# A change to a kernel

A Trainium2 kernel in raw Bass. Each change is traced through the code before it is run; then its result is given, and at the end why.

## The inputs

From the reference program:

~~~python
kernel_name = 'mk_adj_seq_d4_adj_r2_c84df9'
~~~

The reference program's inputs, by name, type and shape:

~~~text
x: float32 [8, 1024, 256]
adj: float32 [8, 1024, 1024]
L0_gnn_fc_w: float32 [256, 256]
L0_gnn_fc_b: float32 [256]
L0_gnn_q_w: float32 [1, 256]
L0_gnn_q_b: float32 [1]
L0_gnn_k_w: float32 [1, 256]
L0_gnn_k_b: float32 [1]
L1_gnn_Wq: float32 [256, 256]
L1_gnn_bq: float32 [256]
L1_gnn_Wk: float32 [256, 256]
L1_gnn_bk: float32 [256]
L1_gnn_Wc: float32 [256, 256]
L1_gnn_gamma: float32 [256]
L1_gnn_beta: float32 [256]
L2_gnn_Wq: float32 [256, 256]
L2_gnn_bq: float32 [256]
L2_gnn_Wk: float32 [256, 256]
L2_gnn_bk: float32 [256]
L2_gnn_Wv: float32 [256, 256]
L2_gnn_bv: float32 [256]
L2_gnn_Wo: float32 [256, 256]
L2_gnn_bo: float32 [256]
L2_gnn_gamma: float32 [256]
L2_gnn_beta: float32 [256]
L3_gnn_Wq: float32 [256, 256]
L3_gnn_bq: float32 [256]
L3_gnn_Wk: float32 [256, 256]
L3_gnn_bk: float32 [256]
L3_gnn_Wv: float32 [256, 256]
L3_gnn_bv: float32 [256]
L3_gnn_Wo: float32 [256, 256]
L3_gnn_bo: float32 [256]
L3_gnn_g1: float32 [256]
L3_gnn_b1: float32 [256]
L3_gnn_g2: float32 [256]
L3_gnn_b2: float32 [256]
L3_gnn_Wf1: float32 [256, 1024]
L3_gnn_bf1: float32 [1024]
L3_gnn_Wf2: float32 [1024, 256]
L3_gnn_bf2: float32 [256]
~~~

## The kernel

This version passes the check below. Parts that the changes do not touch are left out, as marked.

~~~python
from contextlib import ExitStack
import concourse.bass as bass
from concourse import mybir
F32 = mybir.dt.float32
BF16 = mybir.dt.bfloat16
ACT = mybir.ActivationFunctionType
ALU = mybir.AluOpType
AX = mybir.AxisListType
P = 128
N = 1024
D = 256
T = N // P
C = D // P
HALF = 512
H = 8
DK = D // H
FF = 4 * D
F = FF // P
AUG = 3 * DK + 1
LAG = 3
RING = 4
POOL_TILES = (0, 2, 3, 5, 7)
DVE_TILES = tuple(t for t in range(T) if t not in POOL_TILES)
EARLY_EXPS = (1, 2, 5, 6)
EARLY_MASKS = (3, 4, 6, 7)
EPS = 1e-5
AUG_DMAS = 6
AUG_COUNT = 16 * 2 * AUG_DMAS
LOWEST = -3.0e38
LINEAR = [
# ... lines 31 to 40 left out
PART_UNITS = [(0, 0, 0), (0, 1, 0), (0, 0, 1), (0, 1, 1), (1, 0, 0), (1, 0, 1), (1, 1, 0), (1, 1, 1)]
UPPER = ("proj0", "q2.1", "k2.1", "v2", "q3.1", "k3.1", "v3")
UNITS = [(name, i, owners[i % len(owners)]) for name, units, owners in LINEAR for i in units]
PLACE = {(name, i): at for at, (name, i, _) in enumerate(UNITS)}
N_LIN = len(UNITS)
N_ACT = sum(o == "A" for _, _, o in UNITS)
N_DVE = N_LIN - N_ACT
LIN_BANKS = 4
def bank_of(name, i):
    return PLACE[(name, i)] % LIN_BANKS + (LIN_BANKS if name in UPPER else 0)
CONSTS = 8
NORM_ORDER = [(0, 0, 0), (0, 1, 0), (0, 2, 0), (0, 0, 1), (0, 1, 1), (0, 3, 0), (0, 2, 1), (0, 3, 1),
              *((1, i, 1) for i in range(4))]
SCALED_AFTER = {(1, 0): 0, (2, 0): 1, (0, 1): 2, (2, 1): 3}
NORMS = T + len(NORM_ORDER)
DVE_STEPS = 127
DVE_STEPS_START = 10
def emptied_before(name, i):
    at = PLACE[(name, i)]
    a = sum(o == "A" for _, _, o in UNITS[:at])
    return a, at - a
def build(nc, a, out):
    B = out.shape[0]
    with ExitStack() as ctx:
        def sb(name, shape, dt=F32):
            return ctx.enter_context(nc.sbuf_tensor(name, shape, dt))
        def sem(name):
            return ctx.enter_context(nc.semaphore(name))
        ps = ctx.enter_context(nc.psum_tensor("ps", [P, 8, HALF], F32))
        flat = ps[:, :, :].rearrange("p b n -> p (b n)")
        x_in = sb("x_in", [P, T, D])
        y = sb("y", [P, T, D])
        y_t = sb("y_t", [P, C, N])
        o_t = y_t
        values = sb("values", [P, T, D])
        x_hat = values
        mask = sb("mask", [P, T, N])
        sums_t = sb("sums_t", [P, C, N])
        region_q = sb("region_q", [P, 4096])
        region_k = sb("region_k", [P, 4096])
        region_p = sb("region_p", [P, 4096])
        q_aug = region_q[:, :].bitcast(BF16).rearrange("p (h n) -> p h n", h=H)
        k_aug = region_k[:, :].bitcast(BF16).rearrange("p (h n) -> p h n", h=H)
        probs = region_p[:, :].rearrange("p (r n) -> p r n", r=RING)
        parts = [region_p[:, 0:2 * N].bitcast(BF16).rearrange("p (s n) -> p s n", s=4),
                 sums_t[:, :, :].rearrange("p c n -> p (c n)").bitcast(BF16).rearrange("p (s n) -> p s n", s=4)]
        mask_exp = sb("mask_exp", [P, 2, N])
        values0 = sb("values0", [P, T, D])
        key_row = sb("key_row", [P, N])
        q_t = region_q[:, 0:C * N].rearrange("p (c n) -> p c n", c=C)
        scores = region_p[:, 0:3 * N].rearrange("p (r n) -> p r n", r=3)
        x_t = region_q[:, 0:C * N].rearrange("p (c n) -> p c n", c=C)
        slack = sums_t
        probs_t = region_k[:, 0:2 * N].rearrange("p (r t q) -> p r t q", r=2, t=T)
        hidden = [region_q[:, :].rearrange("p (f n) -> p f n", f=4),
                  region_k[:, :].rearrange("p (f n) -> p f n", f=4)]
        fcw = region_q[:, 0:C * D].rearrange("p (c n) -> p c n", c=C)
        bias_rep = region_q[:, 1024:1024 + 3 * C * P].rearrange("p (s c n) -> p s c n", s=3, c=C)
        v_head = [sb(f"v_head{i}", [P, T, 2 * DK]) for i in range(2)]
        o_raw = [sb(f"o_raw{i}", [P, HALF]) for i in range(2)]
        row_max = [sb(f"row_max{i}", [P, T]) for i in range(2)]
        row_max_bf = [sb(f"row_max_bf{i}", [P, T], BF16) for i in range(2)]
        max_rows = [sb(f"max_rows{i}", [T, P], BF16) for i in range(2)]
        w = {n: sb(f"w_{n}", [P, C, D + (n == "fc")]) for n in
             ("fc", "q1", "k1", "c1", "q2", "k2", "v2", "o2", "q3", "k3", "v3", "o3")}
# ... lines 106 to 124 left out
        ones = sb("ones", [P, P])
# ... lines 126 to 149 left out
        const_made = sem("const_made")
# ... lines 151 to 160 left out
        act_emptied = sem("act_emptied")
# ... lines 162 to 184 left out
        max_cast = sem("max_cast")
        rows_done = sem("rows_done")
        rows_taken = sem("rows_taken")
        max_row_in = [sem(f"max_row_in{i}") for i in range(2)]
        st_done = sem("st_done")
        exp_done = sem("exp_done")
        masked_dve = sem("masked_dve")
        masked_pool = sem("masked_pool")
        v_ready = sem("v_ready")
        pv_done = sem("pv_done")
        o_out = sem("o_out")
        o_moved = [sem(f"o_moved{i}") for i in range(2)]
        inverted = sem("inverted")
        o_normal = sem("o_normal")
        residual = sem("residual")
        passed = sem("passed")
# ... lines 201 to 209 left out
        ff2_emptied = sem("ff2_emptied")
        stored = sem("stored")
        per_graph = [(x_loaded, 16), (ones_loaded, 16), (lin_done, PLACE[("x_t", 0)]),
                     (act_emptied, emptied_before("x_t", 0)[0]), (x_biased, 1), (dve_emptied, N_DVE),
                     (dve_step, DVE_STEPS - DVE_STEPS_START), (hi_ready, 8 * C), (nat_done, 2 * H * T),
                     (max_done, 2 * H * T), (st_done, 2 * H * 2 * T), (exp_done, 2 * H * 2 * T),
                     (masked_dve, 2 * H * len(DVE_TILES)), (masked_pool, 2 * H * len(POOL_TILES)),
                     (pv_done, 2 * H * T), (o_normal, 6), (inverted, 4), (residual, 3), (ff2_done, 4), (ff2_emptied, 4), (stored, 64)]
        per_graph += [(s, 32) for s in mask_loaded] + [(s, AUG_COUNT) for s in aug_loaded]
        per_graph += [(s, 16 * H) for s in max_row_in] + [(s, 64 * H) for s in o_moved]
        per_graph += [(s, T) for s in (pen_ready, mask_used, s_done, slack_done, leaky_done, t_dve, y_ready, g_ready,
                                       e_ready, g3_ready)]
        per_graph += [(s, 2 * T) for s in (s_ready, p_ready, t_done, t_act, av_done, av_taken, normal)]
        per_graph += [(s, 2 * H) for s in (max_cast, rows_done, rows_taken, v_ready, o_out)]
        per_graph += [(normal_y, 4), (scaled, 4), (shifted, 4), (power_done, len(NORM_ORDER))]
        per_graph += [(s, NORMS) for s in (stats_ready, var_ready, rstd_ready)]
        def norm_count(b, layer, i, k):
            return b * NORMS + T + NORM_ORDER.index((layer, i, k)) + 1
        def att(b, layer, h, per, c):
            pair, k = h
            return (b * (2 * H) + pair * 2) * per + (layer * H + k) * per + c
        FIRST = (0, 0)
        def ahead(head, n=1):
            pair, k = head
            return pair, k + n
        def rows_moved(b, layer, h, i):
            return att(b, layer, h, 32, -32 * i)
        def max_rows_in(b, layer, h, i):
            return att(b, layer, h, 8, -8 * i)
        def number(head):
            pair, k = head
            return pair * 2 + k
        def times(b, per):
            return b[0] * per + b[1] * per if isinstance(b, tuple) else b * per
        def wait_lin(eng, b, name, i):
            eng.wait_ge(lin_done, times(b, N_LIN) + PLACE[(name, i)] + 1)
        def wait_emptied(eng, b, name, i):
            na, nd = emptied_before(name, i)
            if UNITS[PLACE[(name, i)]][2] == "A":
                eng.wait_ge(act_emptied, times(b, N_ACT) + na + 1)
            else:
                eng.wait_ge(dve_emptied, times(b, N_DVE) + nd + 1)
        def wait_all_emptied(eng, b, name, n):
            na, nd = emptied_before(name, n - 1)
            last_a = UNITS[PLACE[(name, n - 1)]][2] == "A"
            eng.wait_ge(act_emptied, times(b, N_ACT) + na + last_a)
            eng.wait_ge(dve_emptied, times(b, N_DVE) + nd + (not last_a))
        setup_dmas, weight_dmas = [], []
        block = ctx.enter_context(nc.Block())
        @block.sync
        def _(sp):
            def load(dst, src, first=False):
                sp.dma_start(dst, src).then_inc(setup_in if first else weights_in, 16)
                (setup_dmas if first else weight_dmas).append(1)
            def tiled(name):
                return a[name].rearrange("(c p) n -> p c n", p=P)
            def load_row(key, name, first=False):
                load(rows[key][:, :], a[name].rearrange("(a n) -> a n", a=1).broadcast_to([P, D]), first)
            def load_x(at):
                sp.dma_start(x_in[:, :, :], a["x"][at].rearrange("(t p) d -> p t d", p=P)).then_inc(x_loaded, 16)
            def load_adjacency(at, t):
                sp.dma_start(mask[:, t, :], a["adj"][at, t * P:(t + 1) * P, :]).then_inc(mask_loaded[t], 16)
# ... lines 272 to 300 left out
            def graph(b, last):
# ... lines 302 to 307 left out
                for layer in range(2):
                    def max_row(h):
                        if h >= 2:
                            sp.wait_ge(max_row_in[h % 2], max_rows_in(b, layer, (0, h), h % 2))
                            sp.sem_inc(passed, 1)
                        sp.wait_ge(rows_taken, att(b, layer, (0, h), 1, 1))
                        sp.dma_start(q_aug[AUG - 1:AUG, h, :], max_rows[h % 2][:, :]).then_inc(max_row_in[h % 2], 16)
                    for g in range(C):
                        wait_emptied(sp, b, "k" + "23"[layer] + "." + str(g), 1)
                        q_high, q_low, k_high, k_low = (parts[g][:, s, :] for s in range(4))
                        for j in range(4):
                            for aug, stack in ((q_aug, (q_high, q_low, q_high)), (k_aug, (k_high, k_high, k_low))):
                                for r, part in enumerate(stack):
                                    sp.dma_start(aug[r * DK:(r + 1) * DK, 4 * g + j, :],
                                                 part[j * DK:(j + 1) * DK, :]).then_inc(aug_loaded[4 * g + j], 16)
                            if (g, j) == (1, 0):
                                max_row(0)
# ... lines 325 to 328 left out
                    for h in range(H):
                        if h + 2 < H:
                            max_row(h + 2)
                        sp.wait_ge(o_out, att(b, layer, (0, h), 1, 1))
                        r, g = DK * (h % 4), h // 4
                        for c in range(2):
                            cut = slice(c * HALF, (c + 1) * HALF)
                            for dst, at in ((o_t, 2 * DK * c), (sums_t, 2 * DK * c + DK)):
                                sp.dma_start(dst[r:r + DK, g, cut], o_raw[h % 2][at:at + DK, :])\
                                  .then_inc(o_moved[h % 2], 16)
                if not last:
                    for t in range(T):
                        load_adjacency(b, t)
                for g in range(4):
# ... lines 343 to 350 left out
        def _(pe):
            pe.wait_ge(setup_in, 16 * len(setup_dmas))
            for c in range(C):
                for o in range(C):
# ... lines 355 to 371 left out
            def turn(name, i, group):
                bank = free_bank(name, i)
                for j in range(4):
                    t = 4 * (i // 2) + j
                    last = nc.tensor.transpose(ps[:, bank, j * P:(j + 1) * P],
                                               group[:, t, (i % 2) * P:(i % 2 + 1) * P], ident[:, :])
                last.then_inc(lin_done, 1)
            def free_bank(name, i):
                bank = bank_of(name, i)
                for before, j, _ in reversed(UNITS[:PLACE[(name, i)]]):
                    if bank_of(before, j) == bank:
                        wait_emptied(pe, graph[0], before, j)
                        return bank
                pe.wait_ge(act_emptied, times(graph[0], N_ACT))
                pe.wait_ge(dve_emptied, times(graph[0], N_DVE))
                return bank
            def nodes_by(name, i, lhs, rhs, tiles):
                bank = 4 + i if name == "ff2" else free_bank(name, i)
                for j in range(2):
                    t = 2 * i + j
                    for c in range(tiles):
                        last = nc.tensor.matmul(ps[:, bank, j * D:(j + 1) * D], lhs(c, t), rhs[:, c, :],
                                                start=(c == 0), stop=(c == tiles - 1))
                last.then_inc(ff2_done if name == "ff2" else lin_done, 1)
            def features_by(name, i, weight, half, m):
                bank = free_bank(name, i)
                for c in range(C):
                    last = nc.tensor.matmul(ps[:, bank, :], weight[:, c, m * P:(m + 1) * P],
                                            y_t[:, c, half * HALF:(half + 1) * HALF],
                                            start=(c == 0), stop=(c == C - 1))
                last.then_inc(lin_done, 1)
            def output_products(b, layer, name):
                def product(i, j, c):
                    return nc.tensor.matmul(ps[:, bank_of(name, i), j * D:(j + 1) * D], y_tile(c, 2 * i + j),
                                            w[name][:, c, :], start=(c == 0), stop=(c == C - 1))
# ... lines 407 to 416 left out
            def y_tile(c, t):
                return y_t[:, c, t * P:(t + 1) * P]
# ... lines 419 to 439 left out
            def head(b, layer, h, i, scores_two_ahead, first=False):
                for t in range(T):
                    rows_now = t == 2 and (scores_two_ahead or i == 0)
                    if rows_now:
                        pe.wait_ge(exp_done, att(b, layer, h, 2 * T, 2 * t))
                        rows_of_maxima(b, layer, ahead(h), 1 - i)
                    if scores_two_ahead:
                        scores_for_maximum(b, layer, ahead(h, 2), t)
                    if t == 0:
                        pe.wait_ge(max_row_in[i], max_rows_in(b, layer, ahead(h, 2), i))
                    for c in range(2):
                        if c == 1 and rows_now:
                            pe.wait_ge(rows_taken, att(b, layer, ahead(h), 1, 1))
                        if c == 1 and first and t == 0:
                            pe.wait_ge(rows_taken, att(b, layer, h, 1, 1))
                        pe.wait_ge(exp_done, att(b, layer, h, 2 * T, 2 * t + c - 1))
                        for m in range(2):
                            last = nc.tensor.matmul(ps[64 * m:64 * m + 64, 4 + c, :],
                                                    k_aug[0:AUG, number(h), t * P + 64 * m:t * P + 64 * m + 64],
                                                    q_aug[0:AUG, number(h), c * HALF:(c + 1) * HALF],
                                                    start=True, stop=True)
                        last.then_inc(st_done, 1)
                    if t >= LAG:
                        with_values(b, layer, h, i, t - LAG)
                    elif not first:
                        with_values(b, layer, ahead(h, -1), 1 - i, T - LAG + t)
            def scores_for_maximum(b, layer, h, t, wait=True):
                if wait:
                    pe.wait_ge(max_done, att(b, layer, h, T, t - 1))
                for c in range(2):
                    for m in range(2):
                        last = nc.tensor.matmul(ps[64 * m:64 * m + 64, 2 * (t % 2) + c, :],
                                                q_aug[0:AUG - 1, number(h), t * P + 64 * m:t * P + 64 * m + 64],
                                                k_aug[0:AUG - 1, number(h), c * HALF:(c + 1) * HALF],
                                                start=True, stop=True)
                last.then_inc(nat_done, 1)
            def rows_of_maxima(b, layer, h, i):
                pe.wait_ge(max_cast, att(b, layer, h, 1, 1))
                nc.tensor.transpose(ps[0:T, 5, 0:P // 2].bitcast(BF16), row_max_bf[i][:, :],
                                    ident_bf[:, :]).then_inc(rows_done, 1)
            def with_values(b, layer, h, i, t):
                if t in DVE_TILES:
                    pe.wait_ge(masked_dve, att(b, layer, h, len(DVE_TILES), DVE_TILES.index(t) + 1))
                else:
                    pe.wait_ge(masked_pool, att(b, layer, h, len(POOL_TILES), POOL_TILES.index(t) + 1))
                if t == 0:
                    pe.wait_ge(v_ready, att(b, layer, h, 1, 1))
                    pe.wait_ge(o_out, att(b, layer, h, 1, -1))
                for c in range(2):
                    last = nc.tensor.matmul(ps[64 * c:64 * c + 64, 6 + i, :], v_head[i][:, t, :],
                                            probs[:, t % RING, c * HALF:(c + 1) * HALF],
                                            start=(t == 0), stop=(t == T - 1))
                last.then_inc(pv_done, 1)
            def head_loaded(b, layer, h):
                pe.wait_ge(aug_loaded[h], b * AUG_COUNT + 16 * AUG_DMAS * (layer + 1))
            def heads(b, layer, v):
                head_loaded(b, layer, 0)
                for t in range(T):
                    scores_for_maximum(b, layer, FIRST, t, t >= 2)
                    if t % 2:
                        nodes_by(v, t // 2, y_tile, w[v], C)
                head_loaded(b, layer, 1)
                for t in range(T):
                    if t == 2:
                        wait_all_emptied(pe, b, v, 4)
                        rows_of_maxima(b, layer, FIRST, 0)
                    scores_for_maximum(b, layer, ahead(FIRST), t)
                pe.wait_ge(ones_loaded, b * 16 + 16)
                for h in range(2, 4):
                    head_loaded(b, layer, h)
                for h in range(2):
                    head(b, layer, (0, h), h, True, h == 0)
                for h in range(4, H):
                    head_loaded(b, layer, h)
                pe.sem_inc(passed, 1)
                for pair in range(1, H // 2 - 1):
                    for i in range(2):
                        head(b, layer, (pair, i), i, True)
                for h in range(H - 2, H):
                    head(b, layer, (0, h), h % 2, False)
                for t in range(T - LAG, T):
                    with_values(b, layer, (0, H - 1), 1, t)
            graph = [0]
            def next_keys(b):
                graph[0] = b
                pe.wait_ge(x_loaded, b * 16 + 32)
                for i in range(4):
                    turn("x_t", i, x_in)
                wait_all_emptied(pe, b, "x_t", 4)
                for i in range(2):
                    bank = free_bank("key0", i)
                    for c in range(C):
                        last = nc.tensor.matmul(ps[:, bank, :], key_w[:, c, :], x_t[:, c, i * HALF:(i + 1) * HALF],
                                                start=(c == 0), stop=(c == C - 1))
                    last.then_inc(lin_done, 1)
            def next_values(b):
                for t in range(T):
                    bank = free_bank("proj0", t)
                    for c in range(C):
                        last = nc.tensor.matmul(ps[:, bank, 0:D + 1], x_t[:, c, t * P:(t + 1) * P], w["fc"][:, c, :],
                                                start=(c == 0), stop=(c == C - 1))
                    last.then_inc(lin_done, 1)
# ... lines 542 to 632 left out
        def _(act):
            def empty_copy(b, name, i, dst):
                wait_lin(act, b, name, i)
                nc.scalar.copy(dst, ps[:, bank_of(name, i), :]).then_inc(act_emptied, 1)
            def empty(b, name, i, dst, func=ACT.Identity, bias=0.0, scale=1.0):
                wait_lin(act, b, name, i)
                nc.scalar.activation(dst, ps[:, bank_of(name, i), :], func, bias=bias,
                                     scale=scale).then_inc(act_emptied, 1)
            def empty_turn(b, name, half):
                dst = y_t[:, 0, half * HALF:(half + 1) * HALF]
                if name == "y2_t":
                    empty_copy(b, name, 2 * half, dst)
                else:
                    k = {"y3_t": "1", "h_t": "2"}[name]
                    empty(b, name, 2 * half, dst, bias=cols["b" + k][:, 0:1], scale=cols["g" + k][:, 0:1])
            def copy_probs(b, layer, t):
                base = b * 2 * T + layer * T
                act.wait_ge(t_done, base + t + 1)
                act.wait_ge(av_done, base + (t - 1 if t >= 2 else 0))
                n = 1 if layer else 2
                nc.scalar.copy(probs_t[:, t % 2, 0:4 * n, :].rearrange("p t q -> p (t q)"),
                               flat[:, 4 * HALF:(4 + n) * HALF]).then_inc(t_act, 1)
            def adjacency_exp(b, t):
                if t >= 2:
                    act.wait_ge(g3_ready, b * T + t - 1)
                nc.scalar.activation(mask_exp[:, t % 2, :], mask[:, t, :], ACT.Exp, bias=minus_ones[:, 0:1],
                                     scale=2.0).then_inc(e_ready, 1)
            def head(b, layer, h, i, first=False, final=False, exps=()):
                for t in range(T):
                    if t == 2 and not final:
                        take_rows(b, layer, ahead(h), 1 - i)
                    for c in range(2):
                        act.wait_ge(st_done, att(b, layer, h, 2 * T, 2 * t + c + 1))
                        if c == 0:
                            act.wait_ge(pv_done, att(b, layer, h, T, t - RING + 1))
                        nc.scalar.activation(probs[:, t % RING, c * HALF:(c + 1) * HALF], ps[:, 4 + c, :], ACT.Exp,
                                             scale=DK ** -0.5).then_inc(exp_done, 1)
                    if t == LAG and not first:
                        take_sums(b, layer, ahead(h, -1), 1 - i)
                    if t in exps:
                        adjacency_exp(b, exps.index(t))
            def take_rows(b, layer, h, i):
                act.wait_ge(rows_done, att(b, layer, h, 1, 1))
                act.wait_ge(max_row_in[i], max_rows_in(b, layer, h, i))
                nc.scalar.copy(max_rows[i][:, :], ps[0:T, 5, 0:P // 2].bitcast(BF16)).then_inc(rows_taken, 1)
            def take_sums(b, layer, h, i):
                act.wait_ge(pv_done, att(b, layer, h, T, T))
                act.wait_ge(o_moved[i], rows_moved(b, layer, h, i))
                nc.scalar.copy(o_raw[i][:, :], ps[:, 6 + i, :]).then_inc(o_out, 1)
            act.wait_ge(const_made, CONSTS)
            def slack_of(b, t):
                act.wait_ge(s_ready, times(b, 2 * T) + t + 1)
                nc.scalar.activation(slack[:, t % 2, :], scores[:, t % 3, :], ACT.Identity,
                                     bias=slack_q[:, t:t + 1], scale=0.01).then_inc(slack_done, 1)
            def exp_of(b, t):
                act.wait_ge(leaky_done, times(b, T) + t + 1)
                nc.scalar.activation(scores[:, t % 3, :], scores[:, t % 3, :], ACT.Exp,
                                     bias=neg_top[:, t:t + 1], accum_out=denom[:, t:t + 1]).then_inc(p_ready, 1)
            def layer0_start(b):
                for t in range(2):
                    slack_of(b, t)
                exp_of(b, 0)
                slack_of(b, 2)
            def layer0(b):
                for t in range(T):
                    copy_probs(b, 0, t)
                    if t + 1 < T:
                        exp_of(b, t + 1)
                    if t + 3 < T:
                        slack_of(b, t + 3)
            def next_keys(b):
                for i in range(4):
                    empty_copy(b, "x_t", i, x_t[:, i % 2, i // 2 * HALF:(i // 2 + 1) * HALF])
                for i in range(2):
                    empty(b, "key0", i, key_row[:, i * HALF:(i + 1) * HALF], bias=qk_const[:, 1:2])
            def next_values(b, tiles):
                for t in tiles:
                    wait_lin(act, b, "proj0", t)
                    bank = bank_of("proj0", t)
                    nc.scalar.copy(values0[:, t, :], ps[:, bank, 0:D])
                    nc.scalar.activation(q_n[:, t:t + 1], ps[:, bank, D:D + 1], ACT.Identity,
                                         bias=qk_const[:, 0:1]).then_inc(act_emptied, 1)
            def whole(b, final):
# ... lines 716 to 722 left out
                for t in range(T + 1):
                    if t < T:
                        act.wait_ge(s_ready, b * 2 * T + T + t + 1)
                        s = scores[:, t % 3, :]
                        nc.scalar.activation(s, s, ACT.Exp, bias=neg_top[:, t:t + 1], scale=D ** -0.5,
# ... lines 728 to 730 left out
                for layer in range(2):
# ... lines 732 to 734 left out
                    for u, (g, q_or_k, half) in enumerate(PART_UNITS):
                        if u == 2:
                            empty_turn(b, "y" + n + "_t", 1)
                        name = "qk"[q_or_k] + n
                        wait_lin(act, b, f"{name}.{g}", half)
                        nc.scalar.activation(parts[g][:, 2 * q_or_k, half * HALF:(half + 1) * HALF],
                                             ps[:, bank_of(f"{name}.{g}", half), :], ACT.Identity,
                                             bias=cols["b" + name][:, g:g + 1]).then_inc(hi_ready, 1)
                    for i in range(4):
                        empty_copy(b, "v" + n, i, values[:, 2 * i:2 * i + 2, :].rearrange("p t d -> p (t d)"))
                    take_rows(b, layer, FIRST, 0)
                    for h in range(2):
                        head(b, layer, (0, h), h, h == 0)
                    with act.Fori(1, H // 2 - 1) as pair:
                        for i in range(2):
                            head(b, layer, (pair, i), i)
# ... lines 751 to 759 left out
                    for place, (at, i, k) in enumerate(NORM_ORDER):
                        if at == layer:
                            act.wait_ge(rstd_ready, norm_count(b, layer, i, k))
                            for t in (2 * i, 2 * i + 1):
                                last = nc.scalar.activation((y, x_hat)[k][:, t, :], y[:, t, :], ACT.Identity,
# ... lines 765 to 792 left out
        def _(dve):
# ... lines 794 to 797 left out
            def then(ins):
                steps[0] += 1
                ins.then_inc(dve_step, 1)
                dve.wait_ge(dve_step, body[0] * DVE_STEPS + steps[0])
            def row(name, n):
                return rows[name][:, :].rearrange("p (a d) -> p a d", a=1).broadcast_to([P, n, D])
            def unit(name, i):
                wait_lin(dve, graph[0], name, i)
                return ps[:, bank_of(name, i), :]
            def empty_turn(name, half):
                dst = y_t[:, 1, half * HALF:(half + 1) * HALF]
                if name == "y2_t":
                    nc.vector.tensor_copy(dst, unit(name, 2 * half + 1)).then_inc(dve_emptied, 1)
                else:
                    k = {"y3_t": "1", "h_t": "2"}[name]
                    nc.vector.tensor_scalar(dst, unit(name, 2 * half + 1), cols["g" + k][:, 1:2],
                                            cols["b" + k][:, 1:2], ALU.mult, ALU.add).then_inc(dve_emptied, 1)
            def copy_probs(b, t):
                base = b * 2 * T + T
                dve.wait_ge(t_done, base + t + 1)
                dve.wait_ge(av_done, base + (t - 1 if t >= 2 else 0))
                nc.vector.tensor_copy(probs_t[:, t % 2, 4:8, :].rearrange("p t q -> p (t q)"), ps[:, 5, :])\
                  .then_inc(t_dve, 1)
            def variances(tiles, negate=False):
# ... lines 822 to 833 left out
                nc.vector.tensor_scalar(var_eps[:, tiles[0]:tiles[-1] + 1], mean_var[:, tiles[0]:tiles[-1] + 1, 1],
                                        EPS, None, ALU.add).then_inc(var_ready, 1)
            def normalize(tiles, dst, behind):
                dve.wait_ge(rstd_ready, graph[0] * NORMS + norms[0] - behind + 1)
                for t in tiles:
                    last = nc.vector.tensor_scalar(dst[:, t, :], y[:, t, :], mean_var[:, t, 0:1], rstd[:, t:t + 1],
                                                   ALU.subtract, ALU.mult)
                then(last)
            def heads_moved(b, layer, g):
                for i in range(2):
                    dve.wait_ge(o_moved[i], rows_moved(b, layer, (0, 4 * g + 4 + i), i))
            def invert_sums(g, cut):
                return nc.vector.reciprocal(sums_t[:, g, cut], sums_t[:, g, cut])
            def make_mask3(b, t):
                dve.wait_ge(e_ready, b * T + t + 1)
                if t in DVE_TILES:
                    dve.wait_ge(masked_dve, att(b, 0, (0, H - 1), len(DVE_TILES), DVE_TILES.index(t) + 1))
                else:
                    dve.wait_ge(masked_pool, att(b, 0, (0, H - 1), len(POOL_TILES), POOL_TILES.index(t) + 1))
                nc.vector.scalar_tensor_tensor(mask[:, t, :], mask[:, t, :], 1.0 / 3.0, mask_exp[:, t % 2, :],
                                               ALU.add, ALU.mult).then_inc(g3_ready, 1)
            def head(b, layer, h, i, maxima_two_ahead, spare=None):
                for t in range(T):
                    if maxima_two_ahead:
                        maximum(b, layer, ahead(h, 2), i, t)
                    if t in DVE_TILES:
                        dve.wait_ge(exp_done, att(b, layer, h, 2 * T, 2 * t + 2))
                        p = probs[:, t % RING, :]
                        nc.vector.tensor_tensor(p, p, mask[:, t, :], ALU.mult).then_inc(masked_dve, 1)
                    if spare is not None:
                        spare(t)
                if maxima_two_ahead:
                    cast_maxima(b, layer, ahead(h, 2), i)
            def maximum(b, layer, h, i, t):
                dve.wait_ge(nat_done, att(b, layer, h, T, t + 1))
                nc.vector.tensor_reduce(row_max[i][:, t:t + 1], flat[:, (t % 2) * N:(t % 2 + 1) * N], AX.X, ALU.max)\
                  .then_inc(max_done, 1)
            def cast_maxima(b, layer, h, i):
                dve.wait_ge(max_done, att(b, layer, h, T, T))
                nc.vector.tensor_copy(row_max_bf[i][:, :], row_max[i][:, :]).then_inc(max_cast, 1)
            nc.vector.memset(ones[:, :], 1.0).then_inc(setup_dve, 1)
            nc.vector.memset(minus_one[:, :], -1.0).then_inc(const_made, 1)
            for i in range(2):
                last = nc.vector.memset(v_head[i][:, :, :], 1.0)
            last.then_inc(const_made, 1)
            nc.vector.memset(minus_ones[:, :], -1.0).then_inc(const_made, 1)
            nc.vector.memset(minus_half[:, :], -0.5).then_inc(const_made, 1)
            dve.wait_ge(setup_dve, 1)
            dve.wait_ge(setup_in, 16 * len(setup_dmas))
            for i, key in enumerate(("fc_b", "bv2", "bv3")):
                for c in range(C):
# ... lines 885 to 894 left out
            for i, key in enumerate(("bo2", "bo3")):
                nc.vector.tensor_tensor(rows[key][:, :], rows[key][:, :], ps[:, 4 + i, 0:D], ALU.add)\
                  .then_inc(const_made, 1)
            dve.wait_ge(const_made, CONSTS)
            def masked_top(b, t):
                s = scores[:, t % 3, :]
                dve.wait_ge(pen_ready, times(b, T) + t + 1)
                dve.sem_inc(passed, 1)
                then(nc.vector.tensor_tensor_reduce(s, s, key_row[:, :], 1.0, LOWEST, ALU.add, ALU.max,
                                                    top[:, t:t + 1]))
                then(nc.vector.tensor_scalar(top2[:, t:t + 1], top[:, t:t + 1], q_n[:, t:t + 1], None, ALU.add))
                then(nc.vector.scalar_tensor_tensor(top[:, t:t + 1], top2[:, t:t + 1], 0.01, top2[:, t:t + 1],
                                                    ALU.mult, ALU.max))
                nc.vector.tensor_scalar(neg_top[:, t:t + 1], top[:, t:t + 1], -1.0, None, ALU.mult)\
                  .then_inc(s_ready, 1)
            def leaky(b, t):
                s = scores[:, t % 3, :]
                dve.wait_ge(slack_done, times(b, T) + t + 1)
                nc.vector.scalar_tensor_tensor(s, s, q_n[:, t:t + 1], slack[:, t % 2, :], ALU.add, ALU.max)\
                  .then_inc(leaky_done, 1)
# ... lines 915 to 929 left out
            def start(b, before):
                wait_all_emptied(dve, before, "proj0", T)
                then(nc.vector.tensor_scalar(slack_q[:, :], q_n[:, :], 0.01, None, ALU.mult))
                masked_top(b, 0)
                masked_top(b, 1)
                leaky(b, 0)
                masked_top(b, 2)
# ... lines 937 to 1018 left out
                    def invert_quarter(t):
                        if t % 2:
                            quarter = invert_sums(0, slice(t // 2 * D, (t // 2 + 1) * D))
                            if t == T - 1:
                                then(quarter)
                    def make_early_mask(t):
                        if t in EARLY_MASKS:
                            make_mask3(b, EARLY_MASKS.index(t))
# ... lines 1027 to 1067 left out
            assert steps[0] == DVE_STEPS, steps[0]
            dve.wait_ge(weights_in, 16 * len(weight_dmas))
            for f in range(C):
                nc.vector.tensor_scalar(bk1_rep[:, f, :], ones[:, :], cols["bk1"][:, f:f + 1], None, ALU.mult)\
# ... lines 1072 to 1083 left out
        def _(pool):
            for s, per in per_graph:
                pool.sem_inc(s, per)
            nc.gpsimd.memset(ident[:, :], 0.0).then_inc(ident_made, 1)
            nc.gpsimd.memset(ident_bf[:, :], 0.0).then_inc(ident_made, 1)
            pool.wait_ge(ident_made, 2)
            for m in (ident, ident_bf):
                nc.gpsimd.affine_select(out=m[:, :], in_=m[:, :], compare_op=ALU.not_equal, fill=1.0, base=0,
                                        pattern=[[-1, P]], channel_multiplier=1).then_inc(const_made, 1)
            def copy_values(b, layer, h, i):
                pool.wait_ge(pv_done, att(b, layer, h, T, -T))
                pool.sem_inc(passed, 1)
                nc.gpsimd.tensor_copy(v_head[i][:, :, 0:DK], values[:, :, bass.ds(number(h) * DK, DK)]).then_inc(v_ready, 1)
            def head(b, layer, h, i, last=False):
                for t in POOL_TILES:
                    pool.wait_ge(exp_done, att(b, layer, h, 2 * T, 2 * t + 2))
                    p = probs[:, t % RING, :]
                    nc.gpsimd.tensor_tensor(p, p, mask[:, t, :], ALU.mult).then_inc(masked_pool, 1)
                    if t == POOL_TILES[1] and not last:
                        copy_values(b, layer, ahead(h), 1 - i)
            pool.wait_ge(const_made, CONSTS)
            norms = [0]
            def inverse_deviation(b, tiles):
                norms[0] += 1
                pool.wait_ge(var_ready, b * NORMS + norms[0])
                cut = slice(tiles[0], tiles[-1] + 1)
                power = nc.gpsimd.tensor_tensor(rstd[:, cut], var_eps[:, cut], minus_half[:, cut], ALU.pow)
                if norms[0] <= T:
                    power.then_inc(rstd_ready, 1)
                else:
                    power.then_inc(power_done, 1)
                    pool.wait_ge(power_done, b * len(NORM_ORDER) + norms[0] - T)
                    nc.gpsimd.tensor_tensor(shift[:, cut], neg_mean[:, cut], rstd[:, cut], ALU.mult)\
                      .then_inc(rstd_ready, 1)
            def penalties(b, tiles):
                for t in tiles:
                    pool.wait_ge(mask_loaded[t], times(b, 32) + 16)
                    if t >= 3:
                        pool.wait_ge(t_done, times(b, 2 * T) + t - 2)
                    elif t == 0:
                        pool.wait_ge(pv_done, times(b, 2 * H * T))
                    pool.sem_inc(passed, 1)
                    nc.gpsimd.tensor_scalar(scores[:, t % 3, :], mask[:, t, :], -1.0, 1e9, ALU.add, ALU.mult)\
                      .then_inc(pen_ready, 1)
            def add_bias(b, before):
                wait_lin(pool, before, "x_t", 3)
                nc.gpsimd.tensor_tensor(x_in[:, :, :], x_in[:, :, :],
                                        rows["fc_b"][:, :].rearrange("p (a d) -> p a d", a=1)
                                        .broadcast_to([P, T, D]), ALU.add).then_inc(x_biased, 1)
            def whole(b, final):
                norms[0] = 0
                penalties(b, range(3, T))
                for t in range(T):
                    inverse_deviation(b, range(t, t + 1))
                for layer in range(2):
                    wait_all_emptied(pool, b, ("v2", "v3")[layer], 4)
                    copy_values(b, layer, FIRST, 0)
                    nc.gpsimd.tensor_tensor(y[:, :, :], y[:, :, :],
                                            rows[("bo2", "bo3")[layer]][:, :].rearrange("p (a d) -> p a d", a=1)
                                            .broadcast_to([P, T, D]), ALU.add).then_inc(residual, 1)
                    if layer == 0:
                        pool.wait_ge(g_ready, b * T + T)
                    for h in range(2):
                        head(b, layer, (0, h), h)
                    with pool.Fori(1, H // 2 - 1) as pair:
                        for i in range(2):
                            head(b, layer, (pair, i), i)
                    for h in range(H - 2, H):
                        head(b, layer, (0, h), h % 2, h == H - 1)
                    for half in range(2):
                        pool.wait_ge(inverted, b * 4 + layer * 2 + half + 1)
                        cut = slice(half * HALF, (half + 1) * HALF)
                        nc.gpsimd.tensor_tensor(o_t[:, 1, cut], o_t[:, 1, cut], sums_t[:, 1, cut], ALU.mult)\
                          .then_inc(o_normal, 1)
                    for at, i, k in NORM_ORDER:
                        if at == layer:
                            inverse_deviation(b, range(2 * i, 2 * i + 2))
                            if layer == 0 and (i, k) in SCALED_AFTER:
                                u = SCALED_AFTER[(i, k)]
                                part = y[:, 2 * u:2 * u + 2, :]
                                pool.wait_ge(scaled, b * 4 + u + 1)
                                nc.gpsimd.tensor_tensor(part, part,
                                                        rows["beta2"][:, :].rearrange("p (a d) -> p a d", a=1)
                                                        .broadcast_to([P, 2, D]), ALU.add).then_inc(shifted, 1)
                pool.wait_ge(normal, b * 2 * T + 2 * T)
                nc.gpsimd.tensor_tensor(y[:, :, :], y[:, :, :],
                                        rows["bf2"][:, :].rearrange("p (a d) -> p a d", a=1)
                                        .broadcast_to([P, T, D]), ALU.add).then_inc(residual, 1)
                if not final:
                    penalties((b, 1), range(3))
                    add_bias((b, 1), b)
            penalties(1, range(3))
            add_bias(1, 0)
            pool.wait_ge(weights_in, 16 * len(weight_dmas))
            with pool.Fori(1, B) as b:
                whole(b, False)
            whole(B, True)
LAYOUTS = {"L0_fc_wT": "L0_gnn_fc_w", "L2_WqT": "L2_gnn_Wq", "L2_WkT": "L2_gnn_Wk", "L2_WvT": "L2_gnn_Wv",
           "L2_WoT": "L2_gnn_Wo", "L1_WqT": "L1_gnn_Wq", "L1_WkT": "L1_gnn_Wk"}
COLUMNS = ("L0_gnn_q_w", "L0_gnn_k_w", "L0_gnn_fc_b", "L1_gnn_bq", "L1_gnn_bk", "L2_gnn_bq", "L2_gnn_bk", "L2_gnn_bv",
           "L3_gnn_bq", "L3_gnn_bk", "L3_gnn_bv", "L3_gnn_g1", "L3_gnn_b1", "L3_gnn_g2", "L3_gnn_b2", "L3_gnn_bf1")
UNUSED = ("L1_gnn_Wq", "L1_gnn_Wk", "L2_gnn_Wq", "L2_gnn_Wk", "L2_gnn_Wv", "L2_gnn_Wo", *(n for n in COLUMNS if n != "L0_gnn_fc_b"))
def kernel(**inputs):
# ... lines 1187 to 1198 left out
    aps = {name: nc.dram_tensor(f"in_{name}", x.shape, mybir.dt.from_np(x.dtype), kind="ExternalInput").ap()
           for name, x in arrays.items()}
    shape = arrays["x"].shape
    result = nc.dram_tensor("result", shape, F32, kind="ExternalOutput").ap()
# ... lines 1203 to 1206 left out
~~~

## The check

Each version is built for the chip and then run in the instruction-level simulator with its race detector on. The run must end, and the outputs must be finite and agree with the reference within bounds. A version can fail by a data race, a semaphore race, a deadlock, NaN or inf, wrong values, a read of memory that it has not written, or a refusal by the build. The simulator fills memory that was never written with NaN and refuses most reads of bytes that still belong to an earlier tile. The race detector takes semaphore waits and drains, with what follows from them, as order. Queue order serves between TensorE's matmuls and transposes, except in the row-tile case below; on another engine it does not order a compute instruction's write after an earlier compute instruction's read, whatever the distance. It also counts as data races, when nothing orders them, two engines on one PSUM bank and 32-partition quadrant, reads included; two matmuls from different row tiles of one tiling mode into one bank and quadrant; and two Pool instructions in which different Q7 cores both read or both write the same 16 partitions, the cores being counted from each operand's start partition. A wait on an engine's compute instruction covers its earlier compute instructions. Most reads of SBUF or PSUM bytes last written under another tensor's name are refused, padding included.

## Change 1, to the kernel above

~~~diff
--- before.py
+++ after.py
@@ -19,8 +19,14 @@
 AUG = 3 * DK + 1
 LAG = 3
 RING = 4
-POOL_TILES = (0, 2, 3, 5, 7)
-DVE_TILES = tuple(t for t in range(T) if t not in POOL_TILES)
+POOL_TILES = {h: (0, 2, 3, 5, 7) for h in range(H - 2)}
+POOL_TILES[H - 2] = (1, 3, 5, 7)
+POOL_TILES[H - 1] = (1, 3, 5)
+DVE_TILES = {h: tuple(t for t in range(T) if t not in POOL_TILES[h]) for h in range(H)}
+POOL_MASKS = sum(len(POOL_TILES[h]) for h in range(H))
+DVE_MASKS = sum(len(DVE_TILES[h]) for h in range(H))
+def masks_before(tiles, h, t):
+    return sum(len(tiles[g]) for g in range(h)) + tiles[h].index(t)
 EARLY_EXPS = (1, 2, 5, 6)
 EARLY_MASKS = (3, 4, 6, 7)
 EPS = 1e-5
@@ -72,7 +78,10 @@
         y = sb("y", [P, T, D])
         y_t = sb("y_t", [P, C, N])
         o_t = y_t
-        values = sb("values", [P, T, D])
+        shelf = sb("shelf", [P, DK + 2 * T * D])
+        sum_weights = shelf[:, 0:DK]
+        values = shelf[:, DK:DK + T * D].rearrange("p (t d) -> p t d", t=T)
+        values0 = shelf[:, DK + T * D:DK + 2 * T * D].rearrange("p (t d) -> p t d", t=T)
         x_hat = values
         mask = sb("mask", [P, T, N])
         sums_t = sb("sums_t", [P, C, N])
@@ -85,7 +94,6 @@
         parts = [region_p[:, 0:2 * N].bitcast(BF16).rearrange("p (s n) -> p s n", s=4),
                  sums_t[:, :, :].rearrange("p c n -> p (c n)").bitcast(BF16).rearrange("p (s n) -> p s n", s=4)]
         mask_exp = sb("mask_exp", [P, 2, N])
-        values0 = sb("values0", [P, T, D])
         key_row = sb("key_row", [P, N])
         q_t = region_q[:, 0:C * N].rearrange("p (c n) -> p c n", c=C)
         scores = region_p[:, 0:3 * N].rearrange("p (r n) -> p r n", r=3)
@@ -96,7 +104,6 @@
                   region_k[:, :].rearrange("p (f n) -> p f n", f=4)]
         fcw = region_q[:, 0:C * D].rearrange("p (c n) -> p c n", c=C)
         bias_rep = region_q[:, 1024:1024 + 3 * C * P].rearrange("p (s c n) -> p s c n", s=3, c=C)
-        v_head = [sb(f"v_head{i}", [P, T, 2 * DK]) for i in range(2)]
         o_raw = [sb(f"o_raw{i}", [P, HALF]) for i in range(2)]
         row_max = [sb(f"row_max{i}", [P, T]) for i in range(2)]
         row_max_bf = [sb(f"row_max_bf{i}", [P, T], BF16) for i in range(2)]
@@ -190,7 +197,6 @@
         exp_done = sem("exp_done")
         masked_dve = sem("masked_dve")
         masked_pool = sem("masked_pool")
-        v_ready = sem("v_ready")
         pv_done = sem("pv_done")
         o_out = sem("o_out")
         o_moved = [sem(f"o_moved{i}") for i in range(2)]
@@ -213,14 +219,14 @@
                      (act_emptied, emptied_before("x_t", 0)[0]), (x_biased, 1), (dve_emptied, N_DVE),
                      (dve_step, DVE_STEPS - DVE_STEPS_START), (hi_ready, 8 * C), (nat_done, 2 * H * T),
                      (max_done, 2 * H * T), (st_done, 2 * H * 2 * T), (exp_done, 2 * H * 2 * T),
-                     (masked_dve, 2 * H * len(DVE_TILES)), (masked_pool, 2 * H * len(POOL_TILES)),
+                     (masked_dve, 2 * DVE_MASKS), (masked_pool, 2 * POOL_MASKS),
                      (pv_done, 2 * H * T), (o_normal, 6), (inverted, 4), (residual, 3), (ff2_done, 4), (ff2_emptied, 4), (stored, 64)]
         per_graph += [(s, 32) for s in mask_loaded] + [(s, AUG_COUNT) for s in aug_loaded]
         per_graph += [(s, 16 * H) for s in max_row_in] + [(s, 64 * H) for s in o_moved]
         per_graph += [(s, T) for s in (pen_ready, mask_used, s_done, slack_done, leaky_done, t_dve, y_ready, g_ready,
                                        e_ready, g3_ready)]
         per_graph += [(s, 2 * T) for s in (s_ready, p_ready, t_done, t_act, av_done, av_taken, normal)]
-        per_graph += [(s, 2 * H) for s in (max_cast, rows_done, rows_taken, v_ready, o_out)]
+        per_graph += [(s, 2 * H) for s in (max_cast, rows_done, rows_taken, o_out)]
         per_graph += [(normal_y, 4), (scaled, 4), (shifted, 4), (power_done, len(NORM_ORDER))]
         per_graph += [(s, NORMS) for s in (stats_ready, var_ready, rstd_ready)]
         def norm_count(b, layer, i, k):
@@ -239,6 +245,11 @@
         def number(head):
             pair, k = head
             return pair * 2 + k
+        def wait_masked(eng, b, layer, h, t):
+            if t in DVE_TILES[h]:
+                eng.wait_ge(masked_dve, (b * 2 + layer) * DVE_MASKS + masks_before(DVE_TILES, h, t) + 1)
+            else:
+                eng.wait_ge(masked_pool, (b * 2 + layer) * POOL_MASKS + masks_before(POOL_TILES, h, t) + 1)
         def times(b, per):
             return b[0] * per + b[1] * per if isinstance(b, tuple) else b * per
         def wait_lin(eng, b, name, i):
@@ -333,7 +344,7 @@
                         r, g = DK * (h % 4), h // 4
                         for c in range(2):
                             cut = slice(c * HALF, (c + 1) * HALF)
-                            for dst, at in ((o_t, 2 * DK * c), (sums_t, 2 * DK * c + DK)):
+                            for dst, at in ((o_t, 2 * DK * c + DK), (sums_t, 2 * DK * c)):
                                 sp.dma_start(dst[r:r + DK, g, cut], o_raw[h % 2][at:at + DK, :])\
                                   .then_inc(o_moved[h % 2], 16)
                 if not last:
@@ -478,15 +489,13 @@
                 nc.tensor.transpose(ps[0:T, 5, 0:P // 2].bitcast(BF16), row_max_bf[i][:, :],
                                     ident_bf[:, :]).then_inc(rows_done, 1)
             def with_values(b, layer, h, i, t):
-                if t in DVE_TILES:
-                    pe.wait_ge(masked_dve, att(b, layer, h, len(DVE_TILES), DVE_TILES.index(t) + 1))
-                else:
-                    pe.wait_ge(masked_pool, att(b, layer, h, len(POOL_TILES), POOL_TILES.index(t) + 1))
+                wait_masked(pe, b, layer, number(h), t)
                 if t == 0:
-                    pe.wait_ge(v_ready, att(b, layer, h, 1, 1))
                     pe.wait_ge(o_out, att(b, layer, h, 1, -1))
+                step = DK + t * D + number(h) * DK
+                ones_and_values = shelf[:, 0:2 * step].rearrange("p (a n) -> p a n", a=2)[:, :, 0:DK]
                 for c in range(2):
-                    last = nc.tensor.matmul(ps[64 * c:64 * c + 64, 6 + i, :], v_head[i][:, t, :],
+                    last = nc.tensor.matmul(ps[64 * c:64 * c + 64, 6 + i, :], ones_and_values,
                                             probs[:, t % RING, c * HALF:(c + 1) * HALF],
                                             start=(t == 0), stop=(t == T - 1))
                 last.then_inc(pv_done, 1)
@@ -846,17 +855,14 @@
                 return nc.vector.reciprocal(sums_t[:, g, cut], sums_t[:, g, cut])
             def make_mask3(b, t):
                 dve.wait_ge(e_ready, b * T + t + 1)
-                if t in DVE_TILES:
-                    dve.wait_ge(masked_dve, att(b, 0, (0, H - 1), len(DVE_TILES), DVE_TILES.index(t) + 1))
-                else:
-                    dve.wait_ge(masked_pool, att(b, 0, (0, H - 1), len(POOL_TILES), POOL_TILES.index(t) + 1))
+                wait_masked(dve, b, 0, H - 1, t)
                 nc.vector.scalar_tensor_tensor(mask[:, t, :], mask[:, t, :], 1.0 / 3.0, mask_exp[:, t % 2, :],
                                                ALU.add, ALU.mult).then_inc(g3_ready, 1)
             def head(b, layer, h, i, maxima_two_ahead, spare=None):
                 for t in range(T):
                     if maxima_two_ahead:
                         maximum(b, layer, ahead(h, 2), i, t)
-                    if t in DVE_TILES:
+                    if t in DVE_TILES[h[1]]:
                         dve.wait_ge(exp_done, att(b, layer, h, 2 * T, 2 * t + 2))
                         p = probs[:, t % RING, :]
                         nc.vector.tensor_tensor(p, p, mask[:, t, :], ALU.mult).then_inc(masked_dve, 1)
@@ -873,9 +879,7 @@
                 nc.vector.tensor_copy(row_max_bf[i][:, :], row_max[i][:, :]).then_inc(max_cast, 1)
             nc.vector.memset(ones[:, :], 1.0).then_inc(setup_dve, 1)
             nc.vector.memset(minus_one[:, :], -1.0).then_inc(const_made, 1)
-            for i in range(2):
-                last = nc.vector.memset(v_head[i][:, :, :], 1.0)
-            last.then_inc(const_made, 1)
+            nc.vector.memset(sum_weights, 1.0).then_inc(const_made, 1)
             nc.vector.memset(minus_ones[:, :], -1.0).then_inc(const_made, 1)
             nc.vector.memset(minus_half[:, :], -0.5).then_inc(const_made, 1)
             dve.wait_ge(setup_dve, 1)
@@ -1090,17 +1094,11 @@
             for m in (ident, ident_bf):
                 nc.gpsimd.affine_select(out=m[:, :], in_=m[:, :], compare_op=ALU.not_equal, fill=1.0, base=0,
                                         pattern=[[-1, P]], channel_multiplier=1).then_inc(const_made, 1)
-            def copy_values(b, layer, h, i):
-                pool.wait_ge(pv_done, att(b, layer, h, T, -T))
-                pool.sem_inc(passed, 1)
-                nc.gpsimd.tensor_copy(v_head[i][:, :, 0:DK], values[:, :, bass.ds(number(h) * DK, DK)]).then_inc(v_ready, 1)
-            def head(b, layer, h, i, last=False):
-                for t in POOL_TILES:
+            def head(b, layer, h):
+                for t in POOL_TILES[h[1]]:
                     pool.wait_ge(exp_done, att(b, layer, h, 2 * T, 2 * t + 2))
                     p = probs[:, t % RING, :]
                     nc.gpsimd.tensor_tensor(p, p, mask[:, t, :], ALU.mult).then_inc(masked_pool, 1)
-                    if t == POOL_TILES[1] and not last:
-                        copy_values(b, layer, ahead(h), 1 - i)
             pool.wait_ge(const_made, CONSTS)
             norms = [0]
             def inverse_deviation(b, tiles):
@@ -1137,19 +1135,18 @@
                     inverse_deviation(b, range(t, t + 1))
                 for layer in range(2):
                     wait_all_emptied(pool, b, ("v2", "v3")[layer], 4)
-                    copy_values(b, layer, FIRST, 0)
                     nc.gpsimd.tensor_tensor(y[:, :, :], y[:, :, :],
                                             rows[("bo2", "bo3")[layer]][:, :].rearrange("p (a d) -> p a d", a=1)
                                             .broadcast_to([P, T, D]), ALU.add).then_inc(residual, 1)
                     if layer == 0:
                         pool.wait_ge(g_ready, b * T + T)
                     for h in range(2):
-                        head(b, layer, (0, h), h)
+                        head(b, layer, (0, h))
                     with pool.Fori(1, H // 2 - 1) as pair:
                         for i in range(2):
-                            head(b, layer, (pair, i), i)
+                            head(b, layer, (pair, i))
                     for h in range(H - 2, H):
-                        head(b, layer, (0, h), h % 2, h == H - 1)
+                        head(b, layer, (0, h))
                     for half in range(2):
                         pool.wait_ge(inverted, b * 4 + layer * 2 + half + 1)
                         cut = slice(half * HALF, (half + 1) * HALF)
~~~

### Trace

1. Hunks in order.
 - `POOL_TILES` and `DVE_TILES` become dicts per head, with `POOL_MASKS`, `DVE_MASKS` and `masks_before`.
 - `shelf` [P, 4128] holds `sum_weights`, `values` and `values0`; the separate `values0` and `v_head` go.
 - Semaphore `v_ready` goes, and `per_graph` uses the new totals.
 - `wait_masked` is added.
 - The SP move takes sums from offset 0 and values from offset DK in each 64-row half of `o_raw`.
 - `with_values` reads a strided stationary operand from `shelf`.
 - `make_mask3` and the DVE `head` use the new tables.
 - A `sum_weights` memset replaces the `v_head` memsets.
 - Pool loses `copy_values`, with its `pv_done` wait and `passed` increment, and its `head` signature changes.

2. Counts. Heads 0 to 5 give Pool 5 tiles each and DVE 3 (1, 4, 6). Head 6 is Pool (1,3,5,7), DVE (0,2,4,6). Head 7 is Pool (1,3,5), DVE (0,2,4,6,7). `POOL_MASKS` = 30+4+3 = 37 and `DVE_MASKS` = 18+4+5 = 27, 64 in all = 8 heads of 8 tiles. Pool's opening increments give 74 and 54, the base for b = 1. First PE wait: b=1, layer 0, head 0, tile 0 is Pool: 2·37+0+1 = 75, Pool's first mask. Middle: head 3, tile 4: 54+9+1+1 = 65, DVE's 11th; DVE has done 9 and then tiles 1, 4. Last in layer 1: head 7, tile 7: 3·27+22+4+1 = 108 = 4·27. The counts agree.

3. Do all engines agree on the table row? PE uses `number(h)`, and its pairs are Python integers: (1,-1) gives 1 and (0,5) gives 5. Pool uses `h[1]`: 0 or 1 inside `Fori`, whose rows equal those of heads 2 to 5, and 6 or 7 outside through `(0, h)`. DVE also uses `h[1]`, but its calls for the last two heads are in left-out lines. PE, ACT and Pool all print `(0, h)` there. The DVE form is not printed, and is not guessed at.

4. Is the stationary operand in bounds and right? `step = DK + t*D + number(h)*DK`. For t=0, h=0: step 32, slice 0:64, blocks [0,32) and [32,64). For t=3, h=4: 32+768+128 = 928; the second block starts at 928, which is `values` element 3·256+128. For t=7, h=7: 32+1792+224 = 2048, slice 0:4096 inside 4128; the second block 2048..2079 ends `values` exactly. The slice `[:, :, 0:DK]` drops the remainder, so `values0` is never read. It gives 2×32 = 64 stationary columns for 64 output partitions, with steps along the partition only and dim 0 over 128 partitions. That matches the operand form the Trainium skill gives in its SBUF page (one start address plus step and count pairs). fp32 at multiples of 4 bytes is aligned. The column tile still starts at 64·c.

5. Does the output order match its readers? The ones columns come first, so PSUM partitions 64c..64c+31 hold sums and 64c+32..64c+63 hold weighted values. `take_sums` copies the whole bank and the DMA uses `(o_t, 2*DK*c + DK), (sums_t, 2*DK*c)`. This is the right swap.

6. Who writes what PE now reads? `sum_weights` is written by DVE in setup. PE waits on `masked_dve` for tile 1 only after tile 0, so the first with_values on Pool tile 0 rests on `masked_pool`; Pool did `pool.wait_ge(const_made, CONSTS)` before any mask, which covers the memset. `const_made` increments: minus_one, sum_weights, minus_ones, minus_half, two bias rows, two selects = 8 = `CONSTS`. `values` are written by ACT `empty_copy` of v2/v3, and `heads` has `wait_all_emptied(pe, b, v, 4)` at t == 2 of the second score loop, before any `with_values`. The removed `v_ready` is not needed for the read after the write.

7. Can `values` be overwritten while PE still reads it? Formerly Pool's copy shielded it. The v3 copy waits `lin_done` of a v3 product, which PE issues in `heads(b, 1, ...)` after the last `with_values` of layer 0. The Trainium skill's TensorE page says matmuls complete in program order, so the wait covers those reads. The same holds for v2 of the next graph. `x_hat` aliases `values`: (0,0,1) is written in layer 0, but only after `rstd_ready`, whose statistics follow from output products that PE issues after the heads. The middle of that chain is left out (output_products, variances); its data dependence on o of head 7 gives the order. `values0` keeps its own columns.

8. What else did Pool's removed `pv_done` wait guard? It guarded the overwrite of `v_head`, which is gone. Pool's probs writes follow `exp_done`, and ACT waited `pv_done` t-3 before that slot was rewritten. The `y` bias addition still has `wait_all_emptied` of v in front. `o_t` group 1 is guarded by `inverted`. The removed `passed` increment has no printed waiter. PE's `v_ready` wait also covered Pool work, and later `masked_pool` waits cover the same instructions.

9. Mask tiles that change owner, against `make_mask3`, which overwrites `mask`. Tile 0: head 7 is DVE, but Pool read it up to head 5. ACT's exp of head 7 tile 0 waits `pv_done` for head 6 up to tile 4, by which PE has waited all of head 5's masks; DVE then waits `exp_done`. Tile 2 is the same. Tile 1: DVE read it to head 5, ordered by the same chain, and Pool reads of heads 6 and 7 are covered by the `masked_pool` wait for head 7. Tile 7: Pool read it in head 6; ACT's tiles in head 7 from t=3 wait pv count ≥0, meaning all of head 6 consumed, and DVE waits exp 7. Ordered. The refill of `mask` by SP comes after `o_out` of head 7, which follows all 64 masks of the layer.

10. New RAW on DVE: in layer 1 head 6, DVE reads mask tiles 0 and 2, which DVE wrote. Six heads of round trips through `exp_done` lie between. They depend on Pool masks issued after Pool waited for v3 units, past the DVE work in front of them. The exact DVE place of late `make_mask3` calls is left out, but the same order already serves Pool's reads of tiles 0 and 2 in head 0.

11. Deadlock in head 7 with early masks? DVE t=3 makes mask 0: e_ready came at ACT t=1. t=4 makes mask 1: it needs Pool tile 1 and ACT t=2. t=6 makes mask 2: ACT t=5 needs g3 count 1. t=7 first masks tile 7, needing exp 7; ACT t=7 needs pv count 4, reached by tiles 0,2 (DVE) and 1,3 (Pool), while exp 3 at ACT t=6 needs g3 count 2, done at DVE t=4. No cycle. Pool's head 7 stops at tile 5, and no wait asks for a fourth.

12. Forecast. No fault follows from the printed lines. The riskiest new access is PE's direct read of `values`: the read after write closes on `wait_all_emptied(pe, b, v, 4)`, and the later overwrites on `rstd_ready` for `x_hat` and on `lin_done` of the next v product for the v copy. What remains is the unprinted DVE head call and the builder's view of a two-block stationary operand. A pass is expected.

Verdict before the run: it passes the check (chance of passing: 85 in 100).

### Result

The version was refused by the build.

~~~text
AssertionError: matmul: the stationary operand (lhsT) lowers to [[4128, 128], [288, 2], [1, 32]], which must be a [K, M] pattern with exactly one free dimension (got 3 dims including the partition dim); slice or rearrange lhsT so its free dims merge (the compiler back end: "RHS AP can only have one free dimension")
  line 597, in whole: heads(b, layer, "v" + n)
  line 520, in heads: head(b, layer, (0, h), h, True, h == 0)
  line 474, in head: with_values(b, layer, h, i, t - LAG)
  line 498, in with_values: last = nc.tensor.matmul(ps[64 * c:64 * c + 64, 6 + i, :], ones_and_values,
~~~

## Trying a fix

The message refuses the stationary operand of the matmul in `with_values`: 128 partitions at row step 4128, then two free dims, [288, 2] and [1, 32]. `step = DK + t * D + number(h) * DK` gives 32 for tile 0 of head 0, where both blocks touch and merge. Tile 1 gives 32 + 256 = 288, the printed step, so `ones_and_values` keeps two dims. Changing `v_head[i][:, t, :]` to that view set the fault off; step 4 checked bounds and columns, not the number of free dims. A repair must supply one free dim per instruction while still reading `values` without a Pool copy. Splitting each product into a ones part and a values part, each written to its own 32 PSUM partitions, does this without a new layout or more SBUF. No other printed matmul uses such a view.

~~~diff
--- before.py
+++ after.py
@@ -493,10 +493,11 @@
                 if t == 0:
                     pe.wait_ge(o_out, att(b, layer, h, 1, -1))
-                step = DK + t * D + number(h) * DK
-                ones_and_values = shelf[:, 0:2 * step].rearrange("p (a n) -> p a n", a=2)[:, :, 0:DK]
+                cols_of_head = slice(number(h) * DK, (number(h) + 1) * DK)
                 for c in range(2):
-                    last = nc.tensor.matmul(ps[64 * c:64 * c + 64, 6 + i, :], ones_and_values,
-                                            probs[:, t % RING, c * HALF:(c + 1) * HALF],
-                                            start=(t == 0), stop=(t == T - 1))
+                    for s, stationary in enumerate((sum_weights, values[:, t, cols_of_head])):
+                        at = 2 * DK * c + DK * s
+                        last = nc.tensor.matmul(ps[at:at + DK, 6 + i, :], stationary,
+                                                probs[:, t % RING, c * HALF:(c + 1) * HALF],
+                                                start=(t == 0), stop=(t == T - 1))
                 last.then_inc(pv_done, 1)
             def head_loaded(b, layer, h):
~~~

Both stationary operands now lower to one free dim, [1, 32]. Outputs start at partitions 0, 32, 64 and 96, one quadrant each, so each `start` clears only its own group, and all four use the full 128 rows, hence one row tile. Sums and values land where the DMAs expect them. `pv_done` still rises once per tile, on the last of four products. The risk left is the unprinted DVE head call and whatever later building was hidden; a pass is likely. Chance of passing: 84 in 100.

The patched version passed the check.

The run confirms that single-run stationary operands build and that the sums and values written to separate 32-partition blocks reach their readers correctly; the patched version was not run on a chip. The patch cures the fault and keeps Pool's `copy_values` and `v_head` removed. It gives up the joint product: each tile now issues four matmuls in place of two. Going back to `v_head` would also supply one run, but undo that removal.

## Why change 1 failed

The deciding rule is the builder's, which cites the compiler back end: after the partition dimension, a stationary operand may keep only one free dimension. Before the change, `v_head[i][:, t, :]` met it for every tile, because Pool's copy put a head's values beside the ones in one run of `2 * DK` columns. Reading `values` in place took that adjacency away from every block but the first.

On a chip. The build refuses this version, so no program exists and nothing reaches a chip.

The trace in hindsight. Step 4 went wrong. It took the operand form of the Trainium skill's SBUF page, a start address with step and count pairs, as enough for a stationary operand. It had already worked out 928 and 2048 as block distances with 32 columns read from each block, so two dimensions that cannot merge were on the page.

Step 3 also has a false sentence, which does not bear on the refusal. It says that PE, ACT and Pool all print `(0, h)` for the last two heads. Only PE and Pool do; the lines after ACT's `Fori` loop are left out, so ACT's form there is no more printed than DVE's.

The printed code gave a warning: the other stationary operands shown, such as `weight[:, c, m * P:(m + 1) * P]` and the removed `v_head[i][:, t, :]`, each have a single free run after the partition. This was the only one with a gap.

Step 12 named "the builder's view of a two-block stationary operand" as a remainder, yet left it unresolved and forecast a pass. The mask counts of step 2 recount correctly: 37, 27, 75, 65 and 108. The patched version keeps those counts, the offsets of step 5 and the waits of steps 6 and 7, and it passed; but they could not rescue an operand that does not build.

To carry over. When a change replaces a contiguous stationary matmul operand with a strided view, write out its step and count pairs for a tile past the first. Outside `perf_mode=DoubleRow`, they must merge to one free dimension, and a first tile whose blocks happen to touch proves nothing.
